# A change to a kernel

A Trainium2 kernel in raw Bass. Each change is traced through the code before it is run; then its result is given, and at the end why.

## The inputs

From the reference program:

~~~python
kernel_name = 'mk_gnn_resnorm_d2_gnn_r16_2f83c0'
~~~

The reference program's inputs, by name, type and shape:

~~~text
x: float32 [2500, 128]
src: int32 [82500]
dst: int32 [82500]
edge_attr_100: float32 [82500, 100]
edge_weight: float32 [82500]
L0_gnn_mlp_w1: float32 [6, 100, 128]
L0_gnn_mlp_b1: float32 [6, 128]
L0_gnn_mlp_w2: float32 [6, 128, 128]
L0_gnn_mlp_b2: float32 [6, 128]
L0_gnn_conv_w1: float32 [6, 128, 128]
L0_gnn_conv_w2: float32 [6, 128, 128]
L0_gnn_conv_b2: float32 [6, 128]
L0_gnn_lin_w: float32 [6, 128, 128]
L0_gnn_lin_b: float32 [6, 128]
L1_gnn_W1: float32 [3, 128, 128]
L1_gnn_b1: float32 [3, 128]
L1_gnn_W2: float32 [3, 128, 128]
L1_gnn_b2: float32 [3, 128]
L1_gnn_eps: float32 [3]
~~~

## The kernel

This version passes the check below. Parts that the changes do not touch are left out, as marked.

~~~python
import concourse.bass as bass
from concourse import mybir
from contextlib import ExitStack
import math
P = 128
N = 2500
E = 82500
F = 128
G = 100
L0 = 6
L1 = 3
TPG = 4
GE = TPG * P
S = 6
U = 18
Q = U // S
NG = -(-E // GE)
NIT = NG // U
assert NG % U == 0 and U % S == 0
EP = NG * GE
LAST_TILES = -(-(E - (NG - 1) * GE) // P)
WIN = 32
KMAX = N // WIN + 1
CH = 512
NCH = -(-N // CH)
NP = NCH * CH
START_MAX = N
NCOL = N + WIN
NB = NP // P
HB = 2
BG = NG // (L0 * NIT)
BT = BG * TPG
EARLY_AT = [(c + 1) * CH * NIT // N + 1 for c in range(NCH - 1)]
# ... lines 34 to 36 left out
COUNT_MAX = 255
CUTOFF = 10.0
LN2 = math.log(2.0)
XCLAMP = 40.0
LN_EPS = 1e-5
# ... lines 42 to 44 left out
COUNT_STEP = {4 + q + q // TPG: q for q in range(BT)}
def gnn_program(nc, xT_d, src_d, srcc_d, dst_d, plan_d, ew_d, attr_d, edge_w_d, b2_d, first_w_d, node_w_d, gin_w_d,
                ident_d, iota_d, out_d):
    f32, i32, bf16, i16 = mybir.dt.float32, mybir.dt.int32, mybir.dt.bfloat16, mybir.dt.int16
    ACT, ALU, AX = mybir.ActivationFunctionType, mybir.AluOpType, mybir.AxisListType
    RMAX = bass.bass_isa.ReduceOp.max
    table_d = [nc.dram_tensor(f"node_table{i}", [NP, F], f32, kind="Internal").ap() for i in range(2)]
    with ExitStack() as ctx:
        def sb(name, shape, dt=f32):
            return ctx.enter_context(nc.sbuf_tensor(name, shape, dt))
        def psum(name, n):
            return [ctx.enter_context(nc.psum_tensor(f"{name}{i}", [P, 512], f32)) for i in range(n)]
        def sem(name):
            return ctx.enter_context(nc.semaphore(name))
        def slot_sems(name, n=S):
            return [sem(f"{name}{i}") for i in range(n)]
        hT = sb("hT", [P, NP])
        aggT = sb("aggT", [P, NP])
        ident = sb("ident", [P, P])
        mean_mat = sb("mean_mat", [P, P])
        ones3 = sb("ones3", [3, P], bf16)
        iota = sb("iota", [P, NP], i16)
        half_col = sb("half_col", [P, 1])
# ... lines 68 to 94 left out
        dst_i, src_i, len_raw, len_mask = (scratch[:, i * NG * TPG:(i + 1) * NG * TPG] for i in range(4))
        dst_i, src_i = dst_i.bitcast(i32), src_i.bitcast(i32)
        ends, ends_all, span = (scratch[:, (4 * TPG + 2 * i) * NG:(4 * TPG + min(2 * i + 2, 5)) * NG] for i in range(3))
        TABLES, ALL = (4 * TPG + 5) * NG, (NB + 1) * NCOL // 2
        CLEAR_ACT = TABLES + 2 * NP
        CLEAR_WAITING = CLEAR_ACT + 2400
        CLEAR_DVE = CLEAR_ACT + 7000
        CLEAR_POOL = CLEAR_DVE + 4800
# ... lines 103 to 114 left out
        rows = sb("rows", [P, S, GE])
# ... lines 116 to 119 left out
        xc = sb("xc", [P, 2, GE])
# ... lines 121 to 123 left out
        lg = sb("lg", [P, 2, GE])
        hid = sb("hid", [P, 3, GE])
        msg = sb("msg", [P, 3, GE])
        onehot = sb("onehot", [P, 2, HB * TPG, WIN])
        msg_flat = msg[:, :, :].rearrange("p b n -> p (b n)").bitcast(bf16)
        hi, mid, lo = parts = [src_hot[:, 0, :], src_hot[:, 1, :], msg_flat[:, 0:NP]]
        ps_h, ps_w, ps_a = (psum(name, 2) for name in ("ps_h", "ps_w", "ps_a"))
        ps_pair = ctx.enter_context(nc.psum_tensor("ps_pair", [P, 1024], f32))
        ps_t = [ps_pair[:, 0:512], ps_pair[:, 512:1024]]
        ps_c = ps_pair[:, 0:(NB + 1) * WIN]
        dst_in, first_in, plan_in, consts_in, consts_set = (sem(s) for s in
# ... lines 135 to 143 left out
            ("early_set", "act_cleared", "pool_cleared", "dve_cleared"))
        attr_in, idx_in, rows_in = slot_sems("attr_in"), slot_sems("idx_in"), slot_sems("rows_in")
        mm1_done, clamp_done, log_done, ssp_done = (slot_sems(s) for s in ("mm1_", "clamp_", "log_", "ssp_"))
        mm2_done, msg_done, hot_done, agg_done, add_done = (slot_sems(s) for s in
                                                            ("mm2_", "msg_", "hot_", "agg_", "add_"))
        equal_done = slot_sems("equal_")
        exp_done = slot_sems("exp_")
        slices_set, win_set, count_slices = sem("slices_set"), sem("win_set"), sem("count_slices")
        tile_hot, tile_counted = slot_sems("tile_hot", TPG), slot_sems("tile_counted", TPG)
        count_added = sem("count_added")
        counts_ready = sem("counts_ready")
# ... lines 155 to 169 left out
        table_rows = [t.rearrange("(c j p) f -> c p j f", j=CH // P, p=P) for t in table_d]
        def load_passes(eng):
            eng.wait_ge(ready, 1)
            return eng.value_load(passes[0:1, 0:1], min_val=1, max_val=KMAX)
        class Uses:
            def __init__(self, eng, n):
                self.eng, self.n, self.regs = eng, n, {}
            def value(self, u, scale=1, prime=1):
                key = (u // S + prime, scale)
                if key not in self.regs:
                    self.regs[key] = self.eng.snap((self.n * Q + (key[0] + 1)) * scale)
                return self.regs[key]
            def wait(self, sems, u):
                self.eng.wait_ge(sems[u % S], self.value(u))
            def wait_count(self, sem, j):
                self.eng.wait_ge(sem, self.value(j * S))
            def wait_dma(self, sems, u, dmas=1):
                self.eng.wait_ge(sems[u % S], self.value(u, 16 * dmas, 0))
        def wait_rows(eng, done, it, u):
            skipped = 16 * (TPG - LAST_TILES) if u % S == (U - 1) % S else 0
            value = done * (NIT * Q * TPG * 16 - skipped) + it * (Q * TPG * 16)
            landed = (u // S + 1) * (TPG * 16)
            if u == U - 1:
                bits = (NIT - 2).bit_length()
                not_last = (it + (2 * 2 ** bits - (NIT - 1))) >> bits & 1
                value, landed = value + not_last * skipped, landed - skipped
            eng.wait_ge(rows_in[u % S], eng.snap(value + landed))
        def half_steps(layer, step_a, sem_b, before=0):
            return ((0, slice(0, CH // 2), half_step, layer * HALF_COPIED + step_a),
                    (1, slice(CH // 2, CH), sem_b, layer * NCH + NCH + before))
        def nodes_in(c):
            return min(CH, N - c * CH)
        def col(t, c):
            return t[:, c * CH:(c + 1) * CH]
        def load_early(eng, it, least=0):
            return eng.value_load(early_now[0:1, bass.ds(it, 1)], min_val=least, max_val=NCH - 1)
        def load_most_edges(eng):
            eng.wait_ge(counts_ready, 1)
            return eng.value_load(most_edges_i[0:1, 0:1], min_val=0, max_val=COUNT_MAX + 1)
        def b2_loads(eng, layer):
            eng.wait_ge(b2_split, layer * 5 + 5)
            for t in range(TPG):
                eng.dma_start(b2_parts[:, t * F:(t + 1) * F], b2_flat[0:1, :, :]).then_inc(b2_in, 16)
        block = ctx.enter_context(nc.Block())
        @block.sync
        def _(sp):
            sp.dma_start(dst_i, dst_d).then_inc(dst_in, 16)
            sp.dma_start(first_w, first_w_d).then_inc(first_in, 16)
            sp.dma_start(hT[:, :], xT_d).then_inc(first_in, 16)
            sp.dma_start(plan[:, :], plan_d).then_inc(plan_in, 16)
            for t, s in ((len_raw, ew_d), (src_i, srcc_d), (ident, ident_d), (iota, iota_d)):
                sp.dma_start(t[:, :], s).then_inc(consts_in, 16)
            def edge_weights(layer):
                sp.dma_start(edge_w[:, :], edge_w_d[bass.ds(layer, 1)].rearrange("a p t -> (a p) t")
                             ).then_inc(edge_w_in, 16)
                sp.dma_start(b2_row[:, :], b2_d[bass.ds(layer, 1)].rearrange("a p t -> (a p) t")
                             ).then_inc(edge_w_in, 16)
            sp.dma_start(node_w[:, :], node_w_d[0]).then_inc(node_w_in, 16)
            edge_weights(0)
            K = load_passes(sp)
            def edge_loads(layer, with_attr):
                with sp.Fori(0, K) as k:
                    with sp.Fori(0, NIT) as it:
                        uses = Uses(sp, layer * (K * NIT) + k * NIT + it)
                        for u in range(U):
                            g = it * U + u
                            uses.wait(msg_done, u - S)
                            sp.dma_start(idx[:, u % S, :], src_d[bass.ds(g, 1)].rearrange("a p t -> (a p) t")
                                         ).then_inc(idx_in[u % S], 16)
                            if with_attr:
                                uses.wait(mm1_done, u - S)
                                sp.dma_start(attr[:, u % S, :], attr_d[bass.ds(g, 1)].rearrange("a p t -> (a p) t")
                                             ).then_inc(attr_in[u % S], 16)
            with sp.Fori(0, L0) as layer:
                edge_loads(layer, True)
                with sp.If(layer < L0 - 1):
                    sp.wait_ge(add_done[(U - 1) % S], (layer + 1) * (K * (NIT * Q)) + 1)
                    edge_weights(layer + 1)
            sp.wait_ge(add_done[(U - 1) % S], L0 * (K * (NIT * Q)) + 1)
            sp.dma_start(xT, xT_d).then_inc(x_in, 16)
            sp.wait_ge(node_w_in, 16 * (L0 + 1))
            sp.wait_ge(proj_done, (L0 + 1) * NCH)
            most = load_most_edges(sp)
            with sp.Fori(0, L1) as g:
                sp.wait_ge(gin_w_free, g + 1)
                sp.dma_start(gin_w[:, :], gin_w_d[bass.ds(g, 1)].rearrange("a p t -> (a p) t")
                             ).then_inc(gin_w_in, 16)
                with sp.If(most > COUNT_MAX):
                    edge_loads(L0 + g, False)
        @block.gpsimd
        def _(pool):
            pool.memset(half_pi[:, :], math.pi / 2).then_inc(consts_set, 1)
            pool.memset(half_col[:, :], 0.5).then_inc(consts_set, 1)
            pool.memset(ones3[:, :], 1.0).then_inc(consts_set, 1)
            pool.memset(ones_mat[:, :], 1.0).then_inc(consts_set, 1)
            pool.memset(mean_mat[:, :], 1.0 / F).then_inc(consts_set, 1)
            pool.memset(eps_col[:, :], LN_EPS).then_inc(consts_set, 1)
            pool.memset(scratch[:, CLEAR_DVE:CLEAR_POOL], 0.0).then_inc(pool_cleared, 1)
            pool.wait_ge(pre, 3)
            pool.partition_all_reduce(ends_all[:, :, :].rearrange("p a g -> p (a g)"),
                                      ends[:, :, :].rearrange("p a g -> p (a g)"), P, RMAX).then_inc(ends_reduced, 1)
            pool.memset(scratch[:, CLEAR_POOL:ALL], 0.0).then_inc(pool_cleared, 1)
            K = load_passes(pool)
            def gather(layer, tables, half):
                pool.wait_ge(table_in, tables * (16 * NCH))
                pool.sem_inc(gate, 1)
                with pool.Fori(0, K) as k:
                    with pool.Fori(0, NIT) as it:
                        uses = Uses(pool, layer * (K * NIT) + k * NIT + it)
                        for u in range(U):
                            uses.wait_dma(idx_in, u)
                            uses.wait(msg_done, u - S)
                            pool.sem_inc(gate, 1)
                            def gather_tiles(tiles):
                                for t in tiles:
                                    pool.indirect_dma_start(
                                        out=rows[:, u % S, t * F:(t + 1) * F], out_offset=None, in_=table_d[half][:, :],
                                        in_offset=bass.IndirectOffsetOnAxis(ap=idx[:, u % S, t:t + 1], axis=0),
                                    ).then_inc(rows_in[u % S], 16)
                            if u < U - 1:
                                gather_tiles(range(TPG))
                            else:
                                gather_tiles(range(LAST_TILES))
                                with pool.If(it < NIT - 1):
                                    gather_tiles(range(LAST_TILES, TPG))
            with pool.Fori(0, L0 // 2) as pair:
                for half in range(2):
                    layer = pool.snap(pair * 2 + half)
                    gather(layer, layer + 1, half)
            most = load_most_edges(pool)
            with pool.If(most > COUNT_MAX):
                with pool.Fori(L0, L0 + L1) as layer:
                    gather(layer, layer + 2, 0)
        @block.tensor
        def _(pe):
            for s in mm1_done + mm2_done + agg_done + tile_counted:
                pe.sem_inc(s, 1)
            def project(c, m, copied):
                pe.wait_ge(proj_copied, copied)
                for j in range(CH // P):
                    mm = pe.matmul(ps_t[c % 2][:, j * P:(j + 1) * P], hT[:, c * CH + j * P:c * CH + (j + 1) * P],
                                   m, start=True, stop=True)
                mm.then_inc(proj_done, 1)
            pe.wait_ge(first_in, 32)
            for c in range(NCH):
# ... lines 315 to 317 left out
            K = load_passes(pe)
            def aggregate(uses, u, source):
                uses.wait(hot_done, u - u % HB)
                uses.wait(add_done, u - 2)
                for t in range(TPG):
                    mm = pe.matmul(ps_a[u % 2][:, 0:WIN], source[:, t * F:(t + 1) * F], onehot[:, u // HB % 2, u % HB * TPG + t, :],
                                   start=(t == 0), stop=(t == TPG - 1))
                mm.then_inc(agg_done[u % S], 1)
            def count_tile(uses, q):
                j, t = q // TPG, q % TPG
                uses.wait_count(tile_hot[t], j)
                if t == 0:
                    uses.wait_count(count_added, j - 1)
                for b in range(NB + 1):
                    src_side = src_hot[:, q % 2, b * P:(b + 1) * P] if b < NB else ones_mat[:, :]
                    mm = pe.matmul(ps_c[:, b * WIN:(b + 1) * WIN], src_side, dst_hot[:, j % 2, t, :],
                                   start=(t == 0 and b % (512 // WIN) == 0), stop=(t == TPG - 1),
                                   skip_group_check=True)
                mm.then_inc(tile_counted[t], 1)
            def chunk_prod1(start, done):
                pe.wait_ge(proj_copied, done + (NCH + 1))
                pe.matmul(ps_t[0], node_w[:, NW_CW2:NW_CW2 + F], aggT[:, bass.ds(start, CH)],
                          start=True, stop=True).then_inc(n_prod1, 1)
            def chunk_prod2(done):
                pe.wait_ge(n_ssp, done)
                pe.matmul(ps_t[1], node_w[:, NW_LIN:NW_LIN + F], step_one, start=True, stop=True
                          ).then_inc(n_prod2, 1)
            def chunk_project(done):
                pe.wait_ge(h_done, done)
                for j in range(CH // P):
                    mm = pe.matmul(ps_t[0][:, j * P:(j + 1) * P], step_one[:, j * P:(j + 1) * P],
                                   node_w[:, NW_NEXT:NW_NEXT + F], start=True, stop=True)
                mm.then_inc(proj_done, 1)
            pe.wait_ge(early_set, 1)
            with pe.Fori(0, L0) as layer:
                with pe.Fori(0, K) as k:
                    with pe.Fori(0, NIT) as it:
                        uses = Uses(pe, layer * (K * NIT) + k * NIT + it)
                        for i in range(U + 4):
                            if i == 0:
                                pe.wait_ge(edge_w_in, layer * 32 + 32)
                                pe.wait_ge(b2_in, layer * (16 * TPG) + 16 * TPG)
                            if i < U:
                                uses.wait_dma(attr_in, i)
                                uses.wait(ssp_done, i - 2)
                                pe.matmul(ps_h[i % 2][:, :], edge_w[0:G, EW_W1:EW_W1 + F], attr[:, i % S, :],
                                          start=True, stop=True).then_inc(mm1_done[i % S], 1)
                            u = i - 2
                            if 0 <= u < U:
                                uses.wait(ssp_done, u)
                                uses.wait(msg_done, u - 2)
                                pe.matmul(ps_w[u % 2][:, :], ones3[:, :], b2_parts[:, :], start=True, stop=False)
                                for t in range(TPG):
                                    mm = pe.matmul(ps_w[u % 2][:, t * F:(t + 1) * F], hid[:, u % 3, t * P:(t + 1) * P],
                                                   edge_w[:, EW_W2:EW_W2 + F], start=False, stop=(t == TPG - 1))
                                mm.then_inc(mm2_done[u % S], 1)
                            u = i - 4
                            if u >= 0:
                                uses.wait(msg_done, u)
                                aggregate(uses, u, msg[:, u % 3, :])
                            if i == 0:
                                with pe.If(load_early(pe, it) > 0):
                                    early = load_early(pe, it, 1)
                                    pe.wait_ge(node_w_in, layer * 16 + 16)
                                    uses.wait(add_done, -1)
                                    uses.wait_count(count_added, -1)
                                    chunk_prod1(pe.snap(early * CH - CH), layer * NCH + early)
                            if i == 2:
# ... lines 386 to 445 left out
            def gin_prod1(g, c):
                pe.wait_ge(z_done, g * NCH + c + 1)
                if c >= 2:
                    pe.wait_ge(n_act, (g + L0) * NCH + c - 1)
                pe.matmul(ps_h[c % 2][:, :], gin_w[:, GW_W1:GW_W1 + F], xc[:, c % 2, :],
                          start=True, stop=True).then_inc(n_prod1, 1)
            def gin_prod2(g, c):
                pe.wait_ge(n_act, (g + L0) * NCH + c + 1)
                if c >= 2:
                    pe.wait_ge(h_done, (g + L0) * NCH + c - 1)
                pe.matmul(ps_w[c % 2][:, :], gin_w[:, GW_W2:GW_W2 + F], hid[:, c % 2, :],
                          start=True, stop=True).then_inc(n_prod2, 1)
            def turn(g, c):
                if c >= 2 or not isinstance(g, int):
                    pe.wait_ge(staged, g * NCH + c - 1)
                for j in range(CH // P):
                    mm = pe.matmul(ps_a[c % 2][:, j * P:(j + 1) * P], hT[:, c * CH + j * P:c * CH + (j + 1) * P],
                                   ident[:, :], start=True, stop=True)
                mm.then_inc(turned, 1)
            def sums(g, c, r, blocks):
                for b in blocks:
                    first, last = (r, b) == (0, 0), (r, b) == (2, NB - 1)
                    if c == 0 and b % (CH // P) == 0:
                        pe.wait_ge((hi_done, mid_done, lo_done)[r], g * NCH + b // (CH // P) + 1)
                    if first:
                        pe.wait_ge(agg_in, g * NCH + c + 1)
                    mm = pe.matmul(ps_t[c % 2][:, 0:nodes_in(c)], parts[r][:, b * P:(b + 1) * P],
                                   counts[:, b, c * CH:c * CH + nodes_in(c)], start=first, stop=last)
                    if last:
                        mm.then_inc(agg_sum, 1)
# ... lines 476 to 523 left out
            for c in range(NCH):
# ... lines 525 to 527 left out
                for j in range(CH // P):
                    mm = pe.matmul(ps_t[c % 2][:, j * P:(j + 1) * P], hT[:, c * CH + j * P:c * CH + (j + 1) * P],
                                   ident[:, :], start=True, stop=True)
                mm.then_inc(out_prod, 1)
        @block.scalar
        def _(act):
            act.preload_act_table_set("natural_log_exp_and_others")
            act.sem_inc(proj_copied, 2)
            for s in exp_done + log_done:
                act.sem_inc(s, 1)
            def store(rows_of_chunk, c, copies, half):
                def to(table):
                    act.wait_ge(proj_copied, copies + 2)
                    act.dma_start(table_rows[table][bass.ds(c, 1)].rearrange("c p j f -> (c p) j f"),
                                  rows_of_chunk.rearrange("p (j f) -> p j f", f=F)).then_inc(table_in, 16)
                if isinstance(half, int):
                    to(half)
                else:
                    with act.If(half > 0):
                        to(1)
                    with act.Else():
                        to(0)
            def project(table, c, half):
                act.wait_ge(proj_done, table * NCH + c + 1)
                act.copy(stage[:, c, :], ps_t[c % 2]).then_inc(proj_copied, 1)
                store(stage[:, c, :], c, table * NCH + c + 1, half)
            for c in range(NCH):
# ... lines 555 to 564 left out
            K = load_passes(act)
            def chunk_softplus(done):
                act.wait_ge(n_clamp, done)
                act.activation(step_one, step_one, ACT.Exp).then_inc(n_exp, 1)
                act.wait_ge(n_exp, done)
                act.activation(step_one, step_one, ACT.Ln, bias=half_col[:, :], scale=0.5).then_inc(n_act, 1)
            def chunk_store(c, done, half):
                act.wait_ge(proj_done, done + NCH)
                act.wait_ge(table_in, (done + (NCH - 1)) * 16)
                act.copy(stage_one, ps_t[0]).then_inc(proj_copied, 1)
                store(stage_one, c, done + NCH, half)
            act.wait_ge(early_set, 1)
            with act.Fori(0, L0) as layer:
                next_half = act.snap((layer + 1) & 1)
                with act.Fori(0, K) as k:
                    with act.Fori(0, NIT) as it:
                        uses = Uses(act, layer * (K * NIT) + k * NIT + it)
                        for u in range(U):
                            if u == 1:
                                with act.If(load_early(act, it) > 0):
                                    chunk_softplus(layer * NCH + load_early(act, it, 1))
                            if u == 3:
                                with act.If(load_early(act, it) > 0):
                                    early = load_early(act, it, 1)
                                    chunk_store(act.snap(early - 1), layer * NCH + early, next_half)
                            uses.wait(clamp_done, u)
                            act.activation(xc[:, u % 2, :], xc[:, u % 2, :], ACT.Exp).then_inc(exp_done[u % S], 1)
                            uses.wait(exp_done, u)
                            act.activation(lg[:, u % 2, :], xc[:, u % 2, :], ACT.Ln, bias=half_col[:, :], scale=0.5
                                           ).then_inc(log_done[u % S], 1)
                with act.If(load_early(act, NIT - 1) > 0):
                    for (i, half, clamp, value), exp, signal in zip(half_steps(layer, HALF_CLAMP, n_clamp),
                                                                    (half_step, n_exp), (half_step, n_act)):
                        act.wait_ge(clamp, value)
                        act.activation(step_one[:, half], step_one[:, half], ACT.Exp).then_inc(exp, 1)
                        act.wait_ge(exp, value + (HALF_EXP - HALF_CLAMP if i == 0 else 0))
                        act.activation(step_one[:, half], step_one[:, half], ACT.Ln, bias=half_col[:, :], scale=0.5
                                       ).then_inc(signal, 1)
                    for (i, half, proj, value), signal in zip(half_steps(layer, HALF_PROJ, proj_done, NCH),
                                                              (half_step, proj_copied)):
                        act.wait_ge(proj, value)
                        act.wait_ge(table_in, (layer * NCH + (2 * NCH - 1)) * 16)
                        act.copy(stage_one[:, half], ps_t[i][:, 0:CH // 2]).then_inc(signal, 1)
                    act.wait_ge(half_step, layer * HALF_COPIED + HALF_COPIED)
                    store(stage_one, NCH - 1, layer * NCH + 2 * NCH, next_half)
# ... lines 610 to 646 left out
            def gin_relu(g, c):
                act.wait_ge(n_prod1, (g + L0) * NCH + c + 1)
                if c >= 2:
                    act.wait_ge(n_prod2, (g + L0) * NCH + c - 1)
                act.activation(hid[:, c % 2, :], ps_h[c % 2][:, :], ACT.Relu,
                               bias=gin_w[:, GW_B1:GW_B1 + 1]).then_inc(n_act, 1)
            def keep_turned(g, c):
                act.wait_ge(turned, g * NCH + c + 1)
                if not isinstance(g, int):
                    act.wait_ge(lo_done, g * NCH + c + 1 - NCH)
                act.copy(stage[:, c, :], ps_a[c % 2][:, :]).then_inc(staged, 1)
# ... lines 658 to 696 left out
            for c in range(NCH):
                act.wait_ge(out_prod, c + 1)
                act.copy(stage[:, c, :], ps_t[c % 2]).then_inc(out_copied, 1)
                act.wait_ge(out_copied, c + 1)
                full = min((N - c * CH) // P, CH // P)
# ... lines 702 to 704 left out
                if rest:
                    act.dma_start(out_d[c * CH + full * P:N, :], stage[0:rest, c, full * F:(full + 1) * F]
                                  ).then_inc(out_done, 16)
            act.wait_ge(out_done, 16 * (NCH + (1 if N % P else 0)))
        @block.vector
        def _(dve):
            for s in clamp_done + ssp_done + msg_done + equal_done + hot_done + add_done + tile_hot + [count_added]:
                dve.sem_inc(s, 1)
            dve.sem_inc(gin_w_free, 1)
            dve.sem_inc(h_kept, 1)
# ... lines 715 to 722 left out
            dve.wait_ge(pre, 2)
            dve.tensor_scalar(ends[:, 0, :], base_f[:, :], -1.0, None, ALU.mult).then_inc(pre, 1)
            def prepare_edge_weights(layer):
                dve.wait_ge(edge_w_in, layer * 32 + 32)
                dve.tensor_scalar(b1_ln2[:, :], edge_w[:, EW_B1:EW_B1 + 1], -LN2, None, ALU.add).then_inc(b1_set, 1)
                for r in range(3):
                    rest = b2_row[:, :] if r == 0 else b2_rest[:, r - 1, :]
                    dve.tensor_copy(b2_flat[:, r, :], rest).then_inc(b2_split, 1)
                    if r < 2:
                        dve.wait_ge(b2_split, layer * 5 + 2 * r + 1)
                        dve.tensor_tensor(b2_rest[:, r, :], rest, b2_flat[:, r, :], ALU.subtract).then_inc(b2_split, 1)
                        dve.wait_ge(b2_split, layer * 5 + 2 * r + 2)
# ... lines 735 to 779 left out
            K = load_passes(dve)
            def windows_of(t, first, tiles):
                return (win_now[:, :].unsqueeze(1).broadcast_to([P, tiles, WIN]),
                        t[:, first:first + tiles].unsqueeze(2).broadcast_to([P, tiles, WIN]))
            def match(u, signal):
                win, dst = windows_of(rel_now, u * TPG, HB * TPG)
                dve.tensor_tensor(onehot[:, u // HB % 2, :, :], win, dst, ALU.is_equal).then_inc(signal[u % S], 1)
            def weigh(uses, u):
                hot = onehot[:, u // HB % 2, :, :]
                uses.wait(equal_done, u)
                dve.tensor_tensor(hot, hot, windows_of(cut_now, u * TPG, HB * TPG)[1], ALU.mult
                                  ).then_inc(hot_done[u % S], 1)
            def add_window(uses, u, it):
                start = dve.value_load(base_i[0:1, bass.ds(it * U + u, 1)], min_val=0, max_val=START_MAX)
                window = aggT[:, bass.ds(start, WIN)]
                uses.wait(agg_done, u)
                uses.wait(add_done, u - 1)
                dve.tensor_tensor(window, window, ps_a[u % 2][:, 0:WIN], ALU.add).then_inc(add_done[u % S], 1)
            def window_starts(k, turn):
                dve.tensor_copy(win_now[:, :], iota[:, bass.ds(k * WIN, WIN)]).then_inc(win_set, 1)
                dve.wait_ge(win_set, turn * 2 + 1)
                dve.tensor_scalar(base_i[:, :], base_f[:, :], win_now[:, 0:1], float(START_MAX), ALU.add, ALU.min
                                  ).then_inc(win_set, 1)
            def count_slices_now(b, n):
                dve.tensor_copy(rel_count[:, :], rel[:, bass.ds(b * BT, BT)]).then_inc(count_slices, 1)
                dve.tensor_copy(src_count[:, :], src_f[:, bass.ds(b * BT, BT)]).then_inc(count_slices, 1)
                dve.wait_ge(count_slices, n * 2 + 2)
            def count_hot(uses, q):
                before = q - 2
                uses.wait_count(tile_counted[before % TPG], before // TPG)
                if q % TPG == 0:
                    win, dst = windows_of(rel_count, q, TPG)
                    dve.tensor_tensor(dst_hot[:, q // TPG % 2, :, :], win, dst, ALU.is_equal)
                dve.tensor_scalar(src_hot[:, q % 2, :], iota[:, :], src_count[:, q:q + 1], None, ALU.is_equal
                                  ).then_inc(tile_hot[q % TPG], 1)
            def add_counts(uses, j, b):
                start = dve.value_load(base_i[0:1, bass.ds(b * BG + j, 1)], min_val=0, max_val=START_MAX)
                window = counts[:, :, bass.ds(start, WIN)]
                uses.wait_count(tile_counted[TPG - 1], j)
                uses.wait_count(count_added, j - 1)
                dve.tensor_tensor(window, window, ps_c.rearrange("p (b w) -> p b w", w=WIN), ALU.add
                                  ).then_inc(count_added, 1)
            def iteration_slices(it, n):
                dve.tensor_copy(rel_now[:, :], rel[:, bass.ds(it * (U * TPG), U * TPG)]).then_inc(slices_set, 1)
                dve.tensor_copy(cut_now[:, :], cut[:, bass.ds(it * (U * TPG), U * TPG)]).then_inc(slices_set, 1)
                dve.wait_ge(slices_set, n * 2 + 2)
            def chunk_clamp(done):
                dve.wait_ge(n_prod1, done)
                dve.tensor_scalar(step_one, ps_t[0], node_w[:, NW_CB2:NW_CB2 + 1], XCLAMP, ALU.add, ALU.min
                                  ).then_inc(n_clamp, 1)
            def chunk_ssp(done):
                dve.wait_ge(n_act, done)
                dve.scalar_tensor_tensor(out=step_one, in0=ps_t[0], scalar=cb2_ln2[:, :],
                                         in1=step_one, op0=ALU.add, op1=ALU.max).then_inc(n_ssp, 1)
            def chunk_h(start, done):
                dve.wait_ge(n_prod2, done)
                dve.wait_ge(h_kept, done)
                for out, signal in ((step_one, h_done), (hT[:, bass.ds(start, CH)], h_kept)):
                    dve.scalar_tensor_tensor(out=out, in0=ps_t[1], scalar=node_w[:, NW_LB:NW_LB + 1],
                                             in1=hT[:, bass.ds(start, CH)], op0=ALU.add, op1=ALU.add
                                             ).then_inc(signal, 1)
            def after_edges(layer):
                with dve.If(layer < L0 - 1):
                    prepare_edge_weights(layer + 1)
                with dve.Else():
                    dve.tensor_reduce(most_edges[:, :], counts[:, NB, 0:N], AX.X, ALU.max).then_inc(pre, 1)
                    dve.wait_ge(pre, 21)
                    dve.tensor_scalar(most_edges_i[:, :], most_edges[:, :], float(COUNT_MAX + 1), None, ALU.min
                                      ).then_inc(counts_ready, 1)
            with dve.Fori(0, L0) as layer:
# ... lines 850 to 852 left out
                with dve.Fori(0, K) as k:
# ... lines 854 to 857 left out
                    with dve.Fori(0, NIT) as it:
# ... lines 859 to 862 left out
                        turn = layer * K + k
                        counted = dve.snap(layer * NIT + it)
                        count_slices_now(counted, n)
                        for i in range(U + 5):
                            if i < U:
                                uses.wait(mm1_done, i)
                                dve.tensor_scalar(xc[:, i % 2, :], ps_h[i % 2][:, :], edge_w[:, EW_B1:EW_B1 + 1],
                                                  XCLAMP, ALU.add, ALU.min).then_inc(clamp_done[i % S], 1)
                            u = i - 1
                            if 0 <= u < U:
                                uses.wait(log_done, u)
                                dve.scalar_tensor_tensor(out=hid[:, u % 3, :], in0=ps_h[u % 2][:, :],
                                                         scalar=b1_ln2[:, :], in1=lg[:, u % 2, :],
                                                         op0=ALU.add, op1=ALU.max).then_inc(ssp_done[u % S], 1)
                            if i >= 5:
                                add_window(uses, i - 5, it)
                            u = i - 3
                            if 0 <= u < U:
                                if u % HB == 0:
                                    match(u, equal_done)
                                uses.wait(mm2_done, u)
                                wait_rows(dve, turn, it, u)
                                dve.tensor_tensor(msg[:, u % 3, :], ps_w[u % 2][:, :], rows[:, u % S, :], ALU.mult
                                                  ).then_inc(msg_done[u % S], 1)
                                if u % HB == 0:
                                    weigh(uses, u)
# ... lines 889 to 970 left out
            def set_eps1(g):
                dve.wait_ge(gin_w_in, g * 16 + 16)
                dve.tensor_scalar(eps1[:, :], gin_w[:, GW_EPS:GW_EPS + 1], 1.0, None, ALU.add).then_inc(eps1_set, 1)
            def gin_z(g, c):
                dve.wait_ge(eps1_set, g + 1)
                dve.wait_ge(agg_in, g * NCH + c + 3)
                if c >= 2:
                    dve.wait_ge(n_prod1, (g + L0) * NCH + c - 1)
                dve.scalar_tensor_tensor(out=xc[:, c % 2, :], in0=col(hT, c), scalar=eps1[:, :],
                                         in1=col(aggT, c), op0=ALU.mult, op1=ALU.add).then_inc(z_done, 1)
            def gin_h(g, c):
                dve.wait_ge(n_prod2, (g + L0) * NCH + c + 1)
                dve.tensor_scalar(col(hT, c), ps_w[c % 2][:, :], gin_w[:, GW_B2:GW_B2 + 1], None, ALU.add
                                  ).then_inc(h_done, 1)
            most = load_most_edges(dve)
            with dve.If(most > COUNT_MAX):
                with dve.Fori(0, L1) as g:
                    set_eps1(g)
                    dve.memset(aggT[:, :], 0.0).then_inc(agg_clear, 1)
                    with dve.Fori(0, K) as k:
# ... lines 991 to 993 left out
                        with dve.Fori(0, NIT) as it:
# ... lines 995 to 998 left out
                            for i in range(U + 1):
                                if i < U and i % HB == 0:
                                    match(i, hot_done)
                                if i >= 1:
                                    add_window(uses, i - 1, it)
                                    dve.sem_inc(msg_done[(i - 1) % S], 1)
                    for c in range(NCH + 2):
                        if c < NCH:
# ... lines 1007 to 1030 left out
def kernel(x, src, dst, edge_attr_100, edge_weight, L0_gnn_mlp_w1, L0_gnn_mlp_b1, L0_gnn_mlp_w2, L0_gnn_mlp_b2,
# ... lines 1032 to 1036 left out
    def arr(a):
        return np.asarray(a)
    def padded(a, n, value=0):
        return np.concatenate([a, np.full((n - a.shape[0],) + a.shape[1:], value, a.dtype)])
    def by_column(a):
        return np.ascontiguousarray(a.reshape(NG * TPG, P).T)
# ... lines 1043 to 1049 left out
    for c, it in enumerate(EARLY_AT):
# ... lines 1051 to 1063 left out
    eps = np.ascontiguousarray(np.broadcast_to(arr(L1_gnn_eps)[:, None, None], (L1, P, 1)))
    gin_w = np.concatenate([arr(L1_gnn_W1), arr(L1_gnn_W2), arr(L1_gnn_b1)[:, :, None],
                            arr(L1_gnn_b2)[:, :, None], eps], axis=2)
    ident = np.eye(P, dtype=np.float32)
    iota = np.ascontiguousarray(np.broadcast_to(np.arange(NP, dtype=np.int16), (P, NP)))
    nc = bacc.Bacc("TRN2", target_bir_lowering=False, num_devices=1)
    arrays, args = {}, []
    for name, a in (("xT", xT), ("src", src_g), ("src_by_column", src_c), ("dst", dst_c), ("plan", plan), ("edge_len", ew_c), ("attr", attr),
# ... lines 1072 to 1074 left out
        args.append(nc.dram_tensor(f"in_{name}", a.shape, mybir.dt.from_np(a.dtype), kind="ExternalInput").ap())
    out = nc.dram_tensor("out", (N, F), mybir.dt.float32, kind="ExternalOutput").ap()
# ... lines 1077 to 1079 left out
~~~

## The check

Each version is built for the chip and then run in the instruction-level simulator with its race detector on. The run must end, and the outputs must be finite and agree with the reference within bounds. A version can fail by a data race, a semaphore race, a deadlock, NaN or inf, wrong values, a read of memory that it has not written, or a refusal by the build. The simulator fills memory that was never written with NaN and refuses most reads of bytes that still belong to an earlier tile.

## Change 1, to the kernel above

~~~diff
--- before.py
+++ after.py
@@ -60,7 +60,8 @@
             return [sem(f"{name}{i}") for i in range(n)]
         hT = sb("hT", [P, NP])
         aggT = sb("aggT", [P, NP])
-        ident = sb("ident", [P, P])
+        ident_fold = sb("ident_fold", [P, P + WIN])
+        ident, fold = ident_fold[:, 0:P], ident_fold[:, P:P + WIN]
         mean_mat = sb("mean_mat", [P, P])
         ones3 = sb("ones3", [3, P], bf16)
         iota = sb("iota", [P, NP], i16)
@@ -124,10 +125,12 @@
         lg = sb("lg", [P, 2, GE])
         hid = sb("hid", [P, 3, GE])
         msg = sb("msg", [P, 3, GE])
+        agg_parts = msg[:, 2, 0:2 * F].rearrange("p (b f) -> p b f", f=F)
         onehot = sb("onehot", [P, 2, HB * TPG, WIN])
         msg_flat = msg[:, :, :].rearrange("p b n -> p (b n)").bitcast(bf16)
         hi, mid, lo = parts = [src_hot[:, 0, :], src_hot[:, 1, :], msg_flat[:, 0:NP]]
         ps_h, ps_w, ps_a = (psum(name, 2) for name in ("ps_h", "ps_w", "ps_a"))
+        ps_part, ps_fold = ps_a[0][:, 0:F], ps_a[1][:, 0:WIN]
         ps_pair = ctx.enter_context(nc.psum_tensor("ps_pair", [P, 1024], f32))
         ps_t = [ps_pair[:, 0:512], ps_pair[:, 512:1024]]
         ps_c = ps_pair[:, 0:(NB + 1) * WIN]
@@ -144,10 +147,11 @@
             ("early_set", "act_cleared", "pool_cleared", "dve_cleared"))
         attr_in, idx_in, rows_in = slot_sems("attr_in"), slot_sems("idx_in"), slot_sems("rows_in")
         mm1_done, clamp_done, log_done, ssp_done = (slot_sems(s) for s in ("mm1_", "clamp_", "log_", "ssp_"))
-        mm2_done, msg_done, hot_done, agg_done, add_done = (slot_sems(s) for s in
-                                                            ("mm2_", "msg_", "hot_", "agg_", "add_"))
-        equal_done = slot_sems("equal_")
+        mm2_done, msg_done, agg_done, add_done = (slot_sems(s) for s in
+                                                            ("mm2_", "msg_", "agg_", "add_"))
+        equal_done, hot_done = ([sem(f"{name}{i}") if i % HB == 0 else None for i in range(S)] for name in ("equal_", "hot_"))
         exp_done = slot_sems("exp_")
+        part_done, part_kept = slot_sems("part_done", 3), slot_sems("part_kept", 3)
         slices_set, win_set, count_slices = sem("slices_set"), sem("win_set"), sem("count_slices")
         tile_hot, tile_counted = slot_sems("tile_hot", TPG), slot_sems("tile_counted", TPG)
         count_added = sem("count_added")
@@ -181,6 +185,11 @@
                 return self.regs[key]
             def wait(self, sems, u):
                 self.eng.wait_ge(sems[u % S], self.value(u))
+            def wait_part(self, sems, u):
+                key = ("part", u // 3)
+                if key not in self.regs:
+                    self.regs[key] = self.eng.snap(self.n * (U // 3) + (u // 3 + 2))
+                self.eng.wait_ge(sems[u % 3], self.regs[key])
             def wait_count(self, sem, j):
                 self.eng.wait_ge(sem, self.value(j * S))
             def wait_dma(self, sems, u, dmas=1):
@@ -217,7 +226,7 @@
             sp.dma_start(first_w, first_w_d).then_inc(first_in, 16)
             sp.dma_start(hT[:, :], xT_d).then_inc(first_in, 16)
             sp.dma_start(plan[:, :], plan_d).then_inc(plan_in, 16)
-            for t, s in ((len_raw, ew_d), (src_i, srcc_d), (ident, ident_d), (iota, iota_d)):
+            for t, s in ((len_raw, ew_d), (src_i, srcc_d), (ident_fold, ident_d), (iota, iota_d)):
                 sp.dma_start(t[:, :], s).then_inc(consts_in, 16)
             def edge_weights(layer):
                 sp.dma_start(edge_w[:, :], edge_w_d[bass.ds(layer, 1)].rearrange("a p t -> (a p) t")
@@ -302,7 +311,7 @@
                     gather(layer, layer + 2, 0)
         @block.tensor
         def _(pe):
-            for s in mm1_done + mm2_done + agg_done + tile_counted:
+            for s in mm1_done + mm2_done + part_done + agg_done + tile_counted:
                 pe.sem_inc(s, 1)
             def project(c, m, copied):
                 pe.wait_ge(proj_copied, copied)
@@ -323,6 +332,18 @@
                     mm = pe.matmul(ps_a[u % 2][:, 0:WIN], source[:, t * F:(t + 1) * F], onehot[:, u // HB % 2, u % HB * TPG + t, :],
                                    start=(t == 0), stop=(t == TPG - 1))
                 mm.then_inc(agg_done[u % S], 1)
+            def aggregate_tiles(uses, u):
+                uses.wait(hot_done, u - u % HB)
+                uses.wait_part(part_kept, u - 1)
+                for t in range(TPG):
+                    mm = pe.matmul(ps_part[t * WIN:(t + 1) * WIN, :], onehot[:, u // HB % 2, u % HB * TPG + t, :],
+                                   msg[:, u % 2, t * F:(t + 1) * F], start=True, stop=True)
+                mm.then_inc(part_done[u % 3], 1)
+            def fold_tiles(uses, u):
+                uses.wait_part(part_kept, u)
+                uses.wait(add_done, u - 1)
+                pe.matmul(ps_fold, agg_parts[:, u % 2, :], fold, start=True, stop=True
+                          ).then_inc(agg_done[u % S], 1)
             def count_tile(uses, q):
                 j, t = q // TPG, q % TPG
                 uses.wait_count(tile_hot[t], j)
@@ -353,7 +374,7 @@
                 with pe.Fori(0, K) as k:
                     with pe.Fori(0, NIT) as it:
                         uses = Uses(pe, layer * (K * NIT) + k * NIT + it)
-                        for i in range(U + 4):
+                        for i in range(U + 5):
                             if i == 0:
                                 pe.wait_ge(edge_w_in, layer * 32 + 32)
                                 pe.wait_ge(b2_in, layer * (16 * TPG) + 16 * TPG)
@@ -372,9 +393,12 @@
                                                    edge_w[:, EW_W2:EW_W2 + F], start=False, stop=(t == TPG - 1))
                                 mm.then_inc(mm2_done[u % S], 1)
                             u = i - 4
+                            if 0 <= u < U:
+                                uses.wait(msg_done, u)
+                                aggregate_tiles(uses, u)
+                            u = i - 5
                             if u >= 0:
-                                uses.wait(msg_done, u)
-                                aggregate(uses, u, msg[:, u % 3, :])
+                                fold_tiles(uses, u)
                             if i == 0:
                                 with pe.If(load_early(pe, it) > 0):
                                     early = load_early(pe, it, 1)
@@ -533,7 +557,7 @@
         def _(act):
             act.preload_act_table_set("natural_log_exp_and_others")
             act.sem_inc(proj_copied, 2)
-            for s in exp_done + log_done:
+            for s in exp_done + log_done + part_kept:
                 act.sem_inc(s, 1)
             def store(rows_of_chunk, c, copies, half):
                 def to(table):
@@ -579,7 +603,7 @@
                 with act.Fori(0, K) as k:
                     with act.Fori(0, NIT) as it:
                         uses = Uses(act, layer * (K * NIT) + k * NIT + it)
-                        for u in range(U):
+                        for u in range(U + 4):
                             if u == 1:
                                 with act.If(load_early(act, it) > 0):
                                     chunk_softplus(layer * NCH + load_early(act, it, 1))
@@ -587,11 +611,17 @@
                                 with act.If(load_early(act, it) > 0):
                                     early = load_early(act, it, 1)
                                     chunk_store(act.snap(early - 1), layer * NCH + early, next_half)
-                            uses.wait(clamp_done, u)
-                            act.activation(xc[:, u % 2, :], xc[:, u % 2, :], ACT.Exp).then_inc(exp_done[u % S], 1)
-                            uses.wait(exp_done, u)
-                            act.activation(lg[:, u % 2, :], xc[:, u % 2, :], ACT.Ln, bias=half_col[:, :], scale=0.5
-                                           ).then_inc(log_done[u % S], 1)
+                            if u < U:
+                                uses.wait(clamp_done, u)
+                                act.activation(xc[:, u % 2, :], xc[:, u % 2, :], ACT.Exp).then_inc(exp_done[u % S], 1)
+                                uses.wait(exp_done, u)
+                                act.activation(lg[:, u % 2, :], xc[:, u % 2, :], ACT.Ln, bias=half_col[:, :], scale=0.5
+                                               ).then_inc(log_done[u % S], 1)
+                            v = u - 4
+                            if v >= 0:
+                                uses.wait_part(part_done, v)
+                                uses.wait(agg_done, v - 2)
+                                act.copy(agg_parts[:, v % 2, :], ps_part).then_inc(part_kept[v % 3], 1)
                 with act.If(load_early(act, NIT - 1) > 0):
                     for (i, half, clamp, value), exp, signal in zip(half_steps(layer, HALF_CLAMP, n_clamp),
                                                                     (half_step, n_exp), (half_step, n_act)):
@@ -708,7 +738,7 @@
             act.wait_ge(out_done, 16 * (NCH + (1 if N % P else 0)))
         @block.vector
         def _(dve):
-            for s in clamp_done + ssp_done + msg_done + equal_done + hot_done + add_done + tile_hot + [count_added]:
+            for s in clamp_done + ssp_done + msg_done + equal_done[::HB] + hot_done[::HB] + add_done + tile_hot + [count_added]:
                 dve.sem_inc(s, 1)
             dve.sem_inc(gin_w_free, 1)
             dve.sem_inc(h_kept, 1)
@@ -789,12 +819,12 @@
                 uses.wait(equal_done, u)
                 dve.tensor_tensor(hot, hot, windows_of(cut_now, u * TPG, HB * TPG)[1], ALU.mult
                                   ).then_inc(hot_done[u % S], 1)
-            def add_window(uses, u, it):
+            def add_window(uses, u, it, sums):
                 start = dve.value_load(base_i[0:1, bass.ds(it * U + u, 1)], min_val=0, max_val=START_MAX)
                 window = aggT[:, bass.ds(start, WIN)]
                 uses.wait(agg_done, u)
                 uses.wait(add_done, u - 1)
-                dve.tensor_tensor(window, window, ps_a[u % 2][:, 0:WIN], ALU.add).then_inc(add_done[u % S], 1)
+                dve.tensor_tensor(window, window, sums, ALU.add).then_inc(add_done[u % S], 1)
             def window_starts(k, turn):
                 dve.tensor_copy(win_now[:, :], iota[:, bass.ds(k * WIN, WIN)]).then_inc(win_set, 1)
                 dve.wait_ge(win_set, turn * 2 + 1)
@@ -863,7 +893,7 @@
                         turn = layer * K + k
                         counted = dve.snap(layer * NIT + it)
                         count_slices_now(counted, n)
-                        for i in range(U + 5):
+                        for i in range(U + 6):
                             if i < U:
                                 uses.wait(mm1_done, i)
                                 dve.tensor_scalar(xc[:, i % 2, :], ps_h[i % 2][:, :], edge_w[:, EW_B1:EW_B1 + 1],
@@ -874,15 +904,16 @@
                                 dve.scalar_tensor_tensor(out=hid[:, u % 3, :], in0=ps_h[u % 2][:, :],
                                                          scalar=b1_ln2[:, :], in1=lg[:, u % 2, :],
                                                          op0=ALU.add, op1=ALU.max).then_inc(ssp_done[u % S], 1)
-                            if i >= 5:
-                                add_window(uses, i - 5, it)
+                            if i >= 6:
+                                add_window(uses, i - 6, it, ps_fold)
                             u = i - 3
                             if 0 <= u < U:
                                 if u % HB == 0:
                                     match(u, equal_done)
                                 uses.wait(mm2_done, u)
                                 wait_rows(dve, turn, it, u)
-                                dve.tensor_tensor(msg[:, u % 3, :], ps_w[u % 2][:, :], rows[:, u % S, :], ALU.mult
+                                uses.wait_part(part_done, u - 2)
+                                dve.tensor_tensor(msg[:, u % 2, :], ps_w[u % 2][:, :], rows[:, u % S, :], ALU.mult
                                                   ).then_inc(msg_done[u % S], 1)
                                 if u % HB == 0:
                                     weigh(uses, u)
@@ -1000,7 +1031,7 @@
                                 if i < U and i % HB == 0:
                                     match(i, hot_done)
                                 if i >= 1:
-                                    add_window(uses, i - 1, it)
+                                    add_window(uses, i - 1, it, ps_a[(i - 1) % 2][:, 0:WIN])
                                     dve.sem_inc(msg_done[(i - 1) % S], 1)
                     for c in range(NCH + 2):
                         if c < NCH:
@@ -1064,7 +1095,7 @@
     eps = np.ascontiguousarray(np.broadcast_to(arr(L1_gnn_eps)[:, None, None], (L1, P, 1)))
     gin_w = np.concatenate([arr(L1_gnn_W1), arr(L1_gnn_W2), arr(L1_gnn_b1)[:, :, None],
                             arr(L1_gnn_b2)[:, :, None], eps], axis=2)
-    ident = np.eye(P, dtype=np.float32)
+    ident = np.concatenate([np.eye(P, dtype=np.float32), np.tile(np.eye(WIN, dtype=np.float32), (P // WIN, 1))], axis=1)
     iota = np.ascontiguousarray(np.broadcast_to(np.arange(NP, dtype=np.int16), (P, NP)))
     nc = bacc.Bacc("TRN2", target_bir_lowering=False, num_devices=1)
     arrays, args = {}, []
~~~

### Trace

1. The hunks in order.
- `ident` becomes columns 0:128 of `ident_fold` [128,160], and `fold` is columns 128:160.
- `agg_parts` is `msg[:, 2, 0:256]` as two 128-column slots. `ps_part` is `ps_a[0][:, 0:128]` and `ps_fold` is `ps_a[1][:, 0:32]`.
- `equal_done` and `hot_done` keep only indices 0, 2, 4. `part_done` and `part_kept` are added, three each.
- `wait_part` is added, counting modulo 3.
- The constant load targets `ident_fold`.
- PE primes `part_done`, and `aggregate_tiles` and `fold_tiles` are added. The PE edge loop grows to U+5.
- ACT primes `part_kept`, its loop grows to U+4, and it copies `ps_part` into `agg_parts`.
- DVE primes the thinner lists, `add_window` takes `sums`, its loop grows to U+6, `msg` uses slot `u % 2`, and a wait on `part_done` is added.
- The fallback passes the old `ps_a` slice. The host array gains four stacked 32x32 identities.

2. Arithmetic. Old: out[f,w] is the sum over t and e of msg[e,f]·onehot[e,w]. New: matmul t has stationary `onehot` [128,32] and moving `msg` [128,128], so it writes [32,128] on partitions 32t to 32t+31. The fold has stationary `agg_parts` [128,128] and moving `fold` [128,32]. With fold[p,w]=1 where p%32=w, it sums the four tiles into [128,32]. The result is the old one, with another order of summation in fp32.

3. Operands. Are the output starts 0, 32, 64, 96 legal? The Trainium skill's TensorE page lists 0/32/64/96 as start partitions and makes the output's start the column tile. M=32 fits each tile, and 128 output columns fill 512 bytes of one bank. Does `start=True` on each of four matmuls in one bank destroy an earlier one? The PSUM page clears bits per bank and written quadrant, not data. Each matmul owns a quadrant and none accumulates, so all four survive. Column tiles may share a bank, and all four use the full rows, so no two row tiles meet. ACT copies PSUM fp32 to SBUF fp32, which is legal.

4. Who writes `fold` before its first read? The DMA `(ident_fold, ident_d)` adds 16 to `consts_in`, with three others. PE shows no direct wait on `consts_in` near `fold_tiles`. Order may come through DVE: `fold_tiles` waits `part_kept`, ACT waits `part_done`, and PE waited `hot_done`, which follows `match`. That reads `win_now`, copied from `iota`, whose load shares `consts_in`. A sound wait for `iota` on that shared semaphore has to be the full 64, which includes `ident_fold`. The DVE wait itself is in left-out lines; the printed dependence points to order. The DMA shapes agree at [128,160], and the dram tensor takes its shape from the array. SBUF growth is 128 bytes.

5. `wait_part` values: `self.n * 6 + u // 3 + 2`, on `sems[u % 3]`. At n=0: u=0 gives sem0≥2, that is prime 1 plus one increment. u=-1 gives index 2, value 1, the prime. u=17 gives index 2, value 7, that is 1+6. At n=1, u=-1 gives 7, the same increment. u=-2 gives index 1, value 7, tile 16. Each semaphore has one incrementing engine after priming, so each wait names one increment. The key ("part", ...) cannot meet an integer-pair key.

6. Thinned lists. `match` and `weigh` run only for even u, so u%6 is 0, 2 or 4. PE waits `u - u % HB`, also even. The fallback `match(i, hot_done)` has `i % HB == 0`. `[::HB]` drops the None entries before the priming. Six semaphores leave and six arrive.

7. Buffers. `ps_part`: tile u waits `part_kept` of u-1, so ACT has read the bank. `ps_fold`: fold u waits `add_done` of u-1, so DVE has read it. These are separate banks, so ACT's read of one and DVE's read of the other do not collide.
`agg_parts` slot v%2: ACT waits `agg_done` of v-2, the last fold from that slot. For v=0 at n=0 this is index 4, value 1, primed.
`msg` slot u%2: DVE waits `part_done` of u-2, the last reader. Slots 0 and 1 cover words 0 to 1023 and `agg_parts` covers 1024 to 1279, so they are disjoint.

8. Does `onehot` still have its protection now that `add_window` lags one step more? `match(u)` runs at i=u+3 and overwrites tiles u-4 and u-3. At that step `add_window(i - 6)` is add u-3, which waits `agg_done` of u-3. Fold u-3 was issued after `part_kept` of u-3, which needs `part_done` of u-3. For u=4, i=7, add 1 is done, so tiles 0 and 1 were read. At u=0 and u=2 the previous iteration's adds all ran. The margin is exactly enough.

9. Deadlock? Middle trip i=10. PE: mm1(10) waits ssp(8) from DVE step 9; mm2(8) waits ssp(8) and msg(6), both DVE step 9; tiles(6) waits msg(6), the hot of block 6 (DVE step 9) and kept(5) from ACT step 9; fold(5) waits kept(5) and add(4), which is DVE step 10.
DVE step 10 needs mm1(10), issued earlier in PE step 10; log(9), before ACT's copy in its step 9; and agg(4), from PE step 9. Its msg(7) needs mm2(7) and part(5), both PE step 9.
ACT step 9 needs clamp(9), then part(5) from PE step 9 and agg(3) from PE step 8. No edge goes forward.
First trip: PE step 4 does tiles(0), ACT step 4 keeps it, PE step 5 folds, DVE step 6 adds. Last: tiles(17) at PE 21, copy at ACT 21, fold at PE 22, add at DVE 23. The ranges 23, 22 and 24 include these and no more.

10. The chunk work. ACT's `chunk_softplus` and `chunk_store` sit at u=1 and 3, before copies begin at 4. PE's `chunk_prod1` at i=0 waits `add_done` of -1, now DVE step 23 of the iteration before, which does not need the new iteration. Count steps end at 4+11+2=17 and use `ps_pair`, not `ps_a`. Parts of these loops are left out.

11. Later users. `lo` is `msg_flat[:, 0:NP]`, 2560 bf16 or 1280 words, which covers `agg_parts` exactly to its end. It belongs to the phase after the edge layers. DVE's last add waited the last fold, hence all ACT copies and PE reads are complete for DVE. If ACT writes `lo`, the chain through the node update gives order, though those lines are left out. `turn` writes `ps_a[0]` on PE after fold(17) waited kept(17); `ps_a[1]` was read by the last add, which precedes the final `hT` that `turn` reads. In the fallback, `aggregate` u=1 waits `add_done` of -1, so `ps_a[1]` is free, and its `msg_done` and `add_done` counts keep 18 per iteration.

12. No fault follows from the printed lines. The riskiest access is DVE's `match` overwriting `onehot` with the adds one step later, closed by `uses.wait(agg_done, u)` in `add_window(uses, i - 6, ...)`. The remaining doubts are the builder's treatment of an output starting at partition 96 and the unseen wait for `consts_in`. The forecast is a pass.

Verdict before the run: it passes the check (chance of passing: 80 in 100).

### Result

The version passed the check. It also gave the right result on a Trainium2 chip.

## Why change 1 passed

A near version failed with a data race:

~~~text
PsumBankConflict: PSUM bank conflict (core 0): Activation READ(ps_a0) and the earlier PE WRITE(ps_a0) both use PSUM bank 4, partitions 0-31, and nothing orders them: the earlier instruction is PE instruction #41 and engine Activation is only synchronized with PE instructions through #35.
Prior Instruction I-1867 :  PE Matmult wait:S[part_kept1]>=R[PE_tmp_1864] out=[dt.float32@ps_a0_set:[[512, 32], [1, 128]]] in=[dt.float32@msg_set:[[1536, 128], [1, 128]], dt.float32@onehot_set:[[512, 128], [1, 32]]] start_tensor_calc=True stop_tensor_calc=True tile_size=(128, 32) tile_position=(0, 0) 
[cut]
~~~

From that version to this one (the hunks that bear on the fault; 2 others are left out):

~~~diff
--- before.py
+++ after.py
@@ -131,5 +131,5 @@
         hi, mid, lo = parts = [src_hot[:, 0, :], src_hot[:, 1, :], msg_flat[:, 0:NP]]
         ps_h, ps_w, ps_a = (psum(name, 2) for name in ("ps_h", "ps_w", "ps_a"))
-        ps_f = [t[:, 256:256 + WIN] for t in ps_a]
+        ps_part, ps_fold = ps_a[0][:, 0:F], ps_a[1][:, 0:WIN]
         ps_pair = ctx.enter_context(nc.psum_tensor("ps_pair", [P, 1024], f32))
         ps_t = [ps_pair[:, 0:512], ps_pair[:, 512:1024]]
@@ -189,5 +189,5 @@
                 key = ("part", u // 3)
                 if key not in self.regs:
-                    self.regs[key] = self.eng.snap(self.n * (U // 3) + (u // 3 + 1))
+                    self.regs[key] = self.eng.snap(self.n * (U // 3) + (u // 3 + 2))
                 self.eng.wait_ge(sems[u % 3], self.regs[key])
             def wait_count(self, sem, j):
@@ -330,18 +330,18 @@
                 uses.wait(add_done, u - 2)
                 for t in range(TPG):
-                    mm = pe.matmul(ps_f[u % 2], source[:, t * F:(t + 1) * F], onehot[:, u // HB % 2, u % HB * TPG + t, :],
+                    mm = pe.matmul(ps_a[u % 2][:, 0:WIN], source[:, t * F:(t + 1) * F], onehot[:, u // HB % 2, u % HB * TPG + t, :],
                                    start=(t == 0), stop=(t == TPG - 1))
                 mm.then_inc(agg_done[u % S], 1)
             def aggregate_tiles(uses, u):
                 uses.wait(hot_done, u - u % HB)
-                uses.wait_part(part_kept, u - 2)
+                uses.wait_part(part_kept, u - 1)
                 for t in range(TPG):
-                    mm = pe.matmul(ps_a[u % 2][t * WIN:(t + 1) * WIN, 0:F], onehot[:, u // HB % 2, u % HB * TPG + t, :],
+                    mm = pe.matmul(ps_part[t * WIN:(t + 1) * WIN, :], onehot[:, u // HB % 2, u % HB * TPG + t, :],
                                    msg[:, u % 2, t * F:(t + 1) * F], start=True, stop=True)
                 mm.then_inc(part_done[u % 3], 1)
             def fold_tiles(uses, u):
                 uses.wait_part(part_kept, u)
-                uses.wait(add_done, u - 2)
-                pe.matmul(ps_f[u % 2], agg_parts[:, u % 2, :], fold, start=True, stop=True
+                uses.wait(add_done, u - 1)
+                pe.matmul(ps_fold, agg_parts[:, u % 2, :], fold, start=True, stop=True
                           ).then_inc(agg_done[u % S], 1)
             def count_tile(uses, q):
@@ -622,5 +622,5 @@
                                 uses.wait_part(part_done, v)
                                 uses.wait(agg_done, v - 2)
-                                act.copy(agg_parts[:, v % 2, :], ps_a[v % 2][:, 0:F]).then_inc(part_kept[v % 3], 1)
+                                act.copy(agg_parts[:, v % 2, :], ps_part).then_inc(part_kept[v % 3], 1)
                 with act.If(load_early(act, NIT - 1) > 0):
                     for (i, half, clamp, value), exp, signal in zip(half_steps(layer, HALF_CLAMP, n_clamp),
@@ -820,10 +820,10 @@
                 dve.tensor_tensor(hot, hot, windows_of(cut_now, u * TPG, HB * TPG)[1], ALU.mult
                                   ).then_inc(hot_done[u % S], 1)
-            def add_window(uses, u, it):
+            def add_window(uses, u, it, sums):
                 start = dve.value_load(base_i[0:1, bass.ds(it * U + u, 1)], min_val=0, max_val=START_MAX)
                 window = aggT[:, bass.ds(start, WIN)]
                 uses.wait(agg_done, u)
                 uses.wait(add_done, u - 1)
-                dve.tensor_tensor(window, window, ps_f[u % 2], ALU.add).then_inc(add_done[u % S], 1)
+                dve.tensor_tensor(window, window, sums, ALU.add).then_inc(add_done[u % S], 1)
             def window_starts(k, turn):
                 dve.tensor_copy(win_now[:, :], iota[:, bass.ds(k * WIN, WIN)]).then_inc(win_set, 1)
~~~

The weakest place was ACT's read of `ps_part`. It holds because `wait_part` snaps `u // 3 + 2`, which counts the priming `pe.sem_inc(s, 1)`. For tile 0 ACT then needs `part_done[0]` at 2, and the prime supplies only 1.

The near version had `u // 3 + 1`. The prime alone met the wait for tile 0, and each later wait was met one use (three tiles) early. The message's PE matmul writes partitions 0-31 of `ps_a0` and waits `part_kept1`. That fits t=0 of `aggregate_tiles` with `(u - 2) % 3 == 1` and u even, so u is a multiple of 6, such as 0. ACT was synchronized with PE only through #35 while the write was #41: likely the copy of that same tile, `ps_a[v % 2]`.

The same diff also separated the banks. Before it, tiles and folds shared each bank, and tiles(u+2) waited only `part_kept` of u, not the DVE's add of u on the same bank. That second race is not run alone. Now each bank has its own use, with `uses.wait_part(part_kept, u - 1)` and `uses.wait(add_done, u - 1)`.

The deciding rule comes from the message and the PSUM page: two engines on one bank and quadrant must be ordered, whatever the columns.

The trace in hindsight. Step 5 decided it: it counted the prime and found "sem0≥2", the value that the near version missed. Step 7 closed the bank reuse.

Step 8 is false in "The margin is exactly enough". DVE's `uses.wait_part(part_done, u - 2)` before the multiply has already waited for tile u-3 one step before `match(u)`: for `match(4)` at i=7, the multiply for u=3 at i=6 waited `part_done` of 1. So one step is spare, and step 12's closing line is not the only one.

Steps 4, 10 and 11 rested partly on left-out lines. The simulator pass settles that the build takes the output at partition 96 and that the checker found the `consts_in` order sufficient; the run on the chip also gave the right result.

To carry over. When a change adds primed semaphores with their own counter, evaluate by hand the first wait for a real tile (index 0 or above) and check that the prime alone cannot meet it. Where matmul outputs share a PSUM bank, order every reader of that bank before the next write, not only readers of the same columns.
